# A change to a kernel

A Trainium2 kernel in raw Bass. Each change is traced through the code before it is run; then its result is given, and at the end why.

## The inputs

From the reference program:

~~~python
kernel_name = 'mk_gnn_resnorm_d2_gnn_r8_c1e341'
~~~

The reference program's inputs, by name, type and shape:

~~~text
x: float32 [6250, 256]
src: int32 [106250]
dst: int32 [106250]
edge_type_16: int32 [106250]
L0_gnn_relvectors: float32 [16, 256]
L0_gnn_w_ih: float32 [768, 256]
L0_gnn_w_hh: float32 [768, 256]
L0_gnn_b_ih: float32 [768]
L0_gnn_b_hh: float32 [768]
L1_gnn_W: float32 [256, 256]
~~~

## The kernel

This version passes the check below. Parts that the changes do not touch are left out, as marked.

~~~python
from contextlib import ExitStack
import concourse.bass as bass
from concourse import mybir
F32, BF16, F16, I32 = mybir.dt.float32, mybir.dt.bfloat16, mybir.dt.float16, mybir.dt.int32
ALU, ACT = mybir.AluOpType, mybir.ActivationFunctionType
AX_X = mybir.AxisListType.X
N, D, E, R = 6250, 256, 106250, 16
P = 128
NT = -(-N // P)
LAST = N - (NT - 1) * P
B = NT + 1
C = 832
# ... lines 13 to 16 left out
H = 8
NG = C // H
J = NG + NT - 1
S = 4
SC = 2 * H
KC = -(-C // P)
KROWS = [min(P, C - k * P) for k in range(KC)]
W0 = D + R
RS = W0 + R
FG = 7
U = 4
FIRST = 2 * U
BD = 30
BEFORE = 12
G3 = 3 * D
CH = 4
G = C // CH
H1 = 4
S1 = 4
NG1 = G // H1
J1 = NG1 + NT - 1
SUB = 16
RND = C // SUB
PB = 8
NB = G // PB
LOOPED = NB // U * U
THIRDS = NB // U
EARLY = (NT - 1) // U * U - 2 * U
ACT_TILES = 5 * FG
BANKS1 = (0, 1, 3, 4)
# ... lines 47 to 57 stand in the diff
    def value(self):
        return self.base + self.k
    def add(self, ins):
        ins.then_inc(self.sem, 1)
        self.k += 1
    def enter(self, i, per):
        self.first, self.per = self.value(), per
        self.base, self.k = i * per + self.first, 0
    def leave(self, trips):
        assert self.k == self.per, self.k
        self.base, self.k = self.first + trips * self.per, 0
def build(nc, x, src, dst, etype, rel, w_ih, w_hh, b_ih, b_hh, w1, out, table0, gdram, xpd):
    ctx = ExitStack()
    with ctx:
        def sb(name, shape, dt=F32):
            return ctx.enter_context(nc.sbuf_tensor(name, shape, dt))
        def sem(name):
            return ctx.enter_context(nc.semaphore(name))
        ps = ctx.enter_context(nc.psum_tensor("ps", [P, 8, 512], F32))
        iota = sb("iota", [P, IO])
        iota_p = sb("iota_p", [P, CH])
        ones_16 = sb("ones_16", [P, P], F16)
        ident = sb("ident", [P, P])
        ones = sb("ones", [P, P])
        neg_half = sb("neg_half", [P, NT])
        zero_bf = sb("zero_bf", [P, P], BF16)
        sums1 = sb("sums1", [P, B * D])
        taken = [0]
# ... lines 86 to 105 left out
        end_a = taken[0]
# ... lines 107 to 109 left out
        begin_b = taken[0]
# ... lines 111 to 113 left out
        end_b = taken[0]
        before = early(P)
        before_16 = early(P, dt=F16)
        xT = early(D)
        dump = early(SUB // 2, B)
# ... lines 119 to 124 stand in the diff
                size = 1
                for d in shape:
# ... lines 127 to 138 left out
        first = again(begin_b, end_b)
# ... lines 140 to 143 left out
        second = again(0, 3 * C)
# ... lines 145 to 151 left out
        g0, g1, cum, off, dif, sq = (planned(CH, B) for _ in range(6))
        past1 = planned(CH, J1)
        colrep1 = planned(CH, P)
        node_t1 = planned(CH * J1)
        grp1 = planned(CH * J1)
        grp_m1 = planned(CH * J1)
        permuted = again(0, end_a)
        def perm_buffers(part):
            return [(part(PB, P, dt=F16), part(PB, G, dt=F16), part(PB, P, dt=F16), part(PB, P, dt=F16))
# ... lines 161 to 166 stand in the diff
        b32 = sb("b32", [P, C])
        m16 = sb("m16", [P, C], F16)
        n16 = sb("n16", [P, C], F16)
        n_end = sb("n_end", [P, CH])
        m_end = sb("m_end", [P, CH])
        marks_n = sb("marks_n", [P, 2, G], F16)
        marks_m = sb("marks_m", [P, P], F16)
        col1 = sb("col1", [P, 3, CH])
        upto1 = sb("upto1", [P, CH])
# ... lines 176 to 178 left out
        deg_rs = sb("deg_rs", [P, NT])
# ... lines 180 to 188 left out
        steps_v = (steps_i[0:1, 0:(J + 2) * 5], steps_i[32:33, :])
        steps0 = steps_v[0].rearrange("p (j w) -> p j w", w=5)
        steps1 = steps_v[1].rearrange("p (j w) -> p j w", w=2)
        free_i, free1_i = steps_i[64:65, 0:P], steps_i[64:65, P:P + CH * NG1]
        node_p1 = sb("node_p1", [P, CH * J1 + 4])
        tkey = sb("tkey", [P, C])
# ... lines 195 to 197 left out
        sums0 = sb("sums0", [P, B * W0])
        wT = sb("wT", [P, 2, 2, G3])
        w1T = sb("w1T", [P, 2, D])
# ... lines 201 to 203 left out
        bias = sb("bias", [P, 4 * D])
        xt = sb("xt", [P, 2, D])
        at1 = [S1 * H1 * D]
        def late(*shape, dt=F32):
            size = 1
            for d in shape:
                size *= d
            words = size * (4 if dt in (F32, I32) else 2) // 4
            view = rows[:, at1[0]:at1[0] + words]
            at1[0] += words
            assert at1[0] <= (S * H + 1) * RS - R
            view = view if dt == F32 else view.bitcast(dt)
# ... lines 216 to 236 stand in the diff
            return [sem(f"{name}{n}") for n in range(2)]
        s_const, s_zero, s_pad, s_edges = sem("s_const"), sem("s_zero"), sem("s_pad"), sem("s_edges")
        s_w, s_brow = sem("s_w"), sem("s_brow")
        s_v = sem("s_v")
        s_sort = sem("s_sort")
        s_ones = sem("s_ones")
        s_wtr, s_wcp, s_bias_mm, s_bias = sem("s_wtr"), sem("s_wcp"), sem("s_bias_mm"), sem("s_bias")
        s_flag_in, s_flag_mm, s_flag, s_nat = sem("s_flag_in"), sem("s_flag_mm"), sem("s_flag"), sem("s_nat")
        s_cnt, s_cnt_mm, s_pos, s_stage = (sem(n) for n in ("s_cnt", "s_cnt_mm", "s_pos", "s_stage"))
        s_pay0, s_sign0, s_cnt_un, s_cnt_un_mm = sem("s_pay0"), sem("s_sign0"), sem("s_cnt_un"), sem("s_cnt_un_mm")
# ... lines 247 to 253 stand in the diff
        s_marks, s_marks_mm = sem("s_marks"), sem("s_marks_mm")
        s_grp, s_free = map(per_layer, ("s_grp", "s_free"))
        s_upto, s_upto_mm = sem("s_upto"), sem("s_upto_mm")
        s_chunk, s_past, s_plan_mm, s_plan_rd = sem("s_chunk"), sem("s_past"), sem("s_plan_mm"), sem("s_plan_rd")
        s_exp = sem("s_exp")
        s_rows = [sem(f"s_rows{k}") for k in range(S * H)]
# ... lines 260 to 272 stand in the diff
                    for c in range(2):
# ... lines 274 to 279 left out
        def _(sp):
# ... lines 281 to 303 left out
            def groups(n, table, count, ring, h, steps):
# ... lines 305 to 307 left out
                with sp.Fori(0, count // ring - 1) as i:
                    for s in range(ring):
                        done = sp.value_load(table[0:1, bass.ds(i * ring + s, 1)], min_val=1, max_val=steps)
                        sp.wait_ge(s_mm[n], done)
                        sp.sem_inc(s_free[n], 1)
                        arrived(n, i + (s + 2) // ring, (s + 2) % ring, h)
# ... lines 314 to 342 stand in the diff
                             sums1[0:rws, bass.ds(t * D, tiles * D)].rearrange("p (s d) -> p s d", d=D)
                             ).then_inc(s_ost, 16)
            with sp.Fori(0, ACT_TILES // FG) as i:
                sp.wait_ge(s_o, i * FG + FG)
                put(i * FG, FG, P)
            sp.wait_ge(s_od, FG)
            put(ACT_TILES, FG, P)
# ... lines 350 to 356 stand in the diff
            Q = nc.gpsimd
            Q.memset(src_i, PAD_KEY).then_inc(s_pad, 1)
            Q.memset(dst_i, PAD_KEY).then_inc(s_pad, 1)
            Q.memset(next_i, PAD_KEY).then_inc(s_pad, 1)
# ... lines 361 to 416 left out
            def gather(n, source, ring, h, stride, known):
# ... lines 418 to 427 left out
                with pool.Fori(0, C // width // 2) as i:
                    for p in range(2):
                        pool.wait_ge(s_ids[n], i * 2 + (p + 1))
                        for s in range(ring):
# ... lines 432 to 435 left out
                            for k in range(h):
                                at = (s * h + k) * stride
                                pool.indirect_dma_start(
                                    rows[:, at:at + D], None, source,
# ... lines 440 to 452 stand in the diff
                Q.tensor_tensor(rs_all[:, a:z], ve_all[:, a:z], neg_half[:, 0:z - a], ALU.pow).then_inc(s_root, 1)
                pool.wait_ge(s_root, q + 1)
                Q.tensor_tensor(mean_all[:, a:z], mean_all[:, a:z], rs_all[:, a:z], ALU.mult).then_inc(s_shift, 1)
        @block.vector
        def _(dve):
# ... lines 458 to 460 left out
            def note(ins):
                order[0].add(ins)
            def settle():
                dve.wait_ge(order[0].sem, order[0].value())
            def step(ins):
                note(ins)
                settle()
# ... lines 468 to 563 left out
            def one_hot(out_ap, keys, count, width):
                return V.tensor_tensor(
                    out_ap, ps[:, 6, 0:width].rearrange("p (a v) -> p a v", a=1).to_broadcast([P, count, width]),
                    keys.rearrange("p (k a) -> p k a", a=1).to_broadcast([P, count, width]), ALU.is_equal)
            def hots(j, h, tiles, load=None):
# ... lines 569 to 579 left out
                V.tensor_tensor(
                    rows[:, bass.ds(dest, H * RS)].rearrange("p (k w) -> p k w", w=RS)[:, :, 0:R],
                    ps[:, 6, 0:R].rearrange("p (a v) -> p a v", a=1).to_broadcast([P, H, R]),
# ... lines 583 to 593 stand in the diff
                        hots(j, j, tiles_of(j))
                before_loop = own.value()
                with dve.Fori(first // U, last // U) as i:
                    if noted:
                        own.base, own.k = (i - first // U) * noted + before_loop, 0
                    tiles = tiles_of(i * U + 2)
                    for u in range(U):
                        j, h = i * U + u, u % 2
                        if task:
                            task(i - first // U, u)
# ... lines 604 to 615 stand in the diff
                    assert own.k == noted
                    own.base, own.k = before_loop + (last - first) // U * noted, 0
            def walk_second(first, last, body, task=None, done=None):
# ... lines 619 to 676 left out
            def counting(r, h):
# ... lines 678 to 689 stand in the diff
                                   ps[:, 4:6, 0:SUB // 2 * B]))
# ... lines 691 to 723 left out
            def plan_second():
# ... lines 725 to 744 left out
                dve.sem_inc(s_past, 1)
                floor_of(n_end[0:NT, :], col1[0:NT, 2, :], P)
                step(V.scalar_tensor_tensor(m_end[0:NT, :], n_end[0:NT, :], -float(P), col1[0:NT, 2, :],
                                            ALU.mult, ALU.add))
# ... lines 749 to 759 stand in the diff
                step(V.reduce_sum(upto1[0:NG1, :], past1[0:NG1], axis=AX_X))
# ... lines 761 to 763 left out
                                            ALU.mult, ALU.add))
# ... lines 765 to 780 stand in the diff
                        q = u // every
                        slot = bufs[q % 2]
                        at = i * per + (g * NB + first + q)
                        dve.wait_ge(s_pp, at + 1)
                        one_hot(slot[0], m16[:, bass.ds(at * PB, PB)], PB, P).then_inc(s_pm, 1)
                        one_hot(slot[1], n16[:, bass.ds(at * PB, PB)], PB, G).then_inc(s_pm, 1)
                return task
# ... lines 788 to 794 left out
            def extract(g, scratch):
                part = slice(g * G, (g + 1) * G)
# ... lines 797 to 807 stand in the diff
                dve.sem_inc(s_tix, G // (S1 * H1) + (1 if g == CH - 1 else 0))
            def gates(t, k):
                dve.wait_ge(s_gi, t + 1)
                dve.wait_ge(s_gx[k], (t - k) * 16 + 32)
                V.tensor_tensor(gate[:, k, :], ps[:, 3, :], xpl[:, k, 0:2 * D], ALU.add).then_inc(s_sum_rz, 1)
                V.tensor_tensor(tA, ps[:, 4, 0:D], bias[:, 2 * D:3 * D], ALU.add).then_inc(s_sum_n, 1)
            def candidate(t, k):
                dve.wait_ge(s_rz, t + 1)
# ... lines 816 to 847 stand in the diff
                                            ALU.mult, ALU.add))
# ... lines 849 to 967 left out
            dve.wait_ge(s_xps[0], (NT - 1) * 8 + 32)
            dve.wait_ge(s_xps[1], (NT - 1) * 8 + 16)
# ... lines 970 to 997 stand in the diff
                    walk_second(at, at + NG1, U)
                    walk_second(at + NG1, at + NG1 + EARLY, 5 * U, done=0)
# ... lines 1000 to 1006 stand in the diff
                walk_second(at + U, at + 2 * U, U)
# ... lines 1008 to 1021 left out
        def _(act):
# ... lines 1023 to 1086 left out
            def values(at, slot):
                act.wait_ge(s_pm, at * 2 + 2)
                for dest, numbers in ((slot[2], a32), (slot[3], b32)):
# ... lines 1090 to 1105 stand in the diff
                    act.wait_ge(s_gi, t)
                A.copy(redT, ps[:, 2, 0:D]).then_inc(s_redT, 1)
            def open_gates(t, k):
                act.wait_ge(s_sum_rz, t + 2)
                A.activation(gate[:, k, :], gate[:, k, :], ACT.Tanh, scale=0.5).then_inc(s_rz, 1)
            def tanh_of(t):
                act.wait_ge(s_t2, t + 1)
                A.activation(nn, tA, ACT.Tanh).then_inc(s_n, 1)
            def node_over(t):
# ... lines 1115 to 1153 stand in the diff
                        values(i * 2 + (g * NB + p), perm1[p])
            act.wait_ge(s_shift, 1)
            with act.Fori(0, ACT_TILES // FG) as i:
                for s in range(FG):
                    part = sums1[:, bass.ds(i * (FG * D) + s * D, D)]
# ... lines 1159 to 1161 left out
        def _(pe):
# ... lines 1163 to 1212 left out
            def walk(first, last, beside=None):
                with pe.Fori(first // U, last // U) as i:
                    for u in range(U):
                        walk_step(0, W0, i * U + u, u)
                        if beside:
                            beside(i - first // U, u)
            def walk_second(first, last, body, beside=None):
                with pe.Fori(0, (last - first) // body) as i:
                    for u in range(body):
                        walk_step(1, D, i * body + (first + u), u)
                        if beside:
                            beside(i, u)
# ... lines 1225 to 1280 left out
            def batch(at, slot):
                pe.wait_ge(s_pv, at * (2 * PB) + 2 * PB)
                for k in range(PB):
                    for w in range(2):
                        last = M.matmul(ps[:, 7, w * G:(w + 1) * G], slot[2 + w][:, k, :], slot[1][:, k, :],
                                        start=False, stop=False)
                last.then_inc(s_pp, 1)
            def begin_chunk(g):
                if g:
                    pe.wait_ge(s_ext, g)
                clear(7, 2 * G)
# ... lines 1292 to 1309 stand in the diff
                last.then_inc(s_rt, 1)
            def inputs(t):
                pe.wait_ge(s_redT, t + 1)
                pe.wait_ge(s_sum_rz, t + 1)
                pe.wait_ge(s_sum_n, t + 1)
                for c in range(2):
                    M.matmul(ps[:, 3, :], redT[:, c * P:c * P + P], wT[:, 0, c, 0:2 * D], start=(c == 0), stop=(c == 1))
                for c in range(2):
# ... lines 1318 to 1345 stand in the diff
            plan()
# ... lines 1347 to 1366 left out
            at += RND - XP - U
# ... lines 1368 to 1409 stand in the diff
                    walk_second(at, at + J1, 5 * U)
# ... lines 1411 to 1444 left out
~~~

## The check

Each version is built for the chip and then run in the instruction-level simulator with its race detector on. The run must end, and the outputs must be finite and agree with the reference within bounds. A version can fail by a data race, a semaphore race, a deadlock, NaN or inf, wrong values, a read of memory that it has not written, or a refusal by the build. The simulator fills memory that was never written with NaN and refuses most reads of bytes that still belong to an earlier tile.

## Change 1, to the kernel above

~~~diff
--- before.py
+++ after.py
@@ -47,11 +47,19 @@
 XB = RND // U * 2
 XP = (NT - 1 - XB) // 2 * U
 IO = max(J, G)
+WIN = FIRST + 2 * RND
+OWN_A = 19
+OWN_B = 1 + -(-(NT - 1 - OWN_A) // FG)
+W8 = 2 * U
+LAST_ROOTS = ((40, 4), (44, 2), (46, 2), (48, 1))
+LAST_NODES = {40: (36,), 41: (37,), 42: (38,), 43: (39,), 44: (40,), 45: (41, 42), 46: (43, 44), 47: (45,), 48: (46,),
+              49: (47, 48)}
+GUESS = 0x5f3759df
 MAGIC = 1.5 * 2.0 ** 23
 EPS = 1e-5
-assert NG1 + NT - 1 == J1 and ACT_TILES <= EARLY and S == S1 == U and NB - THIRDS * U == 2 and (J1 - (3 * THIRDS + 2) * U) % (5 * U) == 0 and NT % 2 == 1 and NT % FG == 0 and NG % (2 * S) == 0 and C % (2 * SC) == 0 and J % U == 0 and J1 % U == 0
+assert NG1 + NT - 1 == J1 and ACT_TILES <= EARLY and S == S1 == U and NB - THIRDS * U == 2 and WIN + 2 * U + 4 * W8 == J and 2 + 4 * 6 == NB and WIN % U == 0 and (J1 - (3 * THIRDS + 2) * U) % (5 * U) == 0 and NT % 2 == 1 and NT % FG == 0 and NG % (2 * S) == 0 and C % (2 * SC) == 0 and J % U == 0 and J1 % U == 0
 assert C * P >= E and C % (S * H) == 0 and RND % U == 0 and SUB % CH == 0 and NG1 % S1 == 0 and G % PB == 0
-assert FIRST + 2 * RND + LOOPED <= J and B * SUB <= 1024
+assert NG + NT - 1 + 6 < WIN + NT and B * SUB <= 1024
 class Count:
     def __init__(self, sem):
         self.sem, self.base, self.k = sem, 0, 0
@@ -119,6 +127,7 @@
         ttyp = early(C, dt=BF16)
         past_by = early(B)
         signs0 = early(B - BD + 1)
+        assert end_b + 2 * W0 + D <= taken[0] - (B - BD + 1) - B - C // 2 and end_a + 2 * G3 + 3 * D + 64 <= begin_b
         def again(first, last):
             at = [first]
             def part(*shape, dt=F32):
@@ -161,6 +170,18 @@
                     for _ in range(2)]
         perm0 = perm_buffers(permuted)
         xp = again(end_a, end_a + 2 * C)(2, G3)
+        beside = again(end_a, end_b)
+        xpl = beside(2, G3)
+        tA, nn, dy = beside(D), beside(D), beside(D)
+        st, mv = beside(6), beside(U, 2)
+        var4, half4, sq4, root4 = (beside(U) for _ in range(4))
+        beside = again(begin_b, end_b)
+        gate = beside(2, 2 * D)
+        ycT, yc, g_out = beside(D), beside(U, D), beside(2, D)
+        beside = again(end_b, end_b + 2 * W0 + D)
+        red, redT = beside(2, W0), beside(D)
+        cnT = again(taken[0], B * D)(P)[0:R, :]
+        deg_half, deg_sq, deg_root = (again(begin_b + 64 * k, begin_b + 64 * k + NT)(NT) for k in range(3))
         stage_i = sb("stage_i", [P, 2, SC], I32)
         stage_v = sb("stage_v", [P, 2, SC, 2])
         a32 = sb("a32", [P, C])
@@ -216,21 +237,11 @@
             if len(shape) == 2:
                 view = view.rearrange("p (a b) -> p a b", a=shape[0])
             return view
-        gate = late(2, 2 * D)
-        red = late(2, W0)
-        yc = late(2, D)
-        xpl = late(2, G3)
-        tA, nn, redT, ycT, dy = late(D), late(D), late(D), late(D), late(D)
-        cnT = late(P)[0:R, :]
-        at1[0] = S1 * H1 * D
         perm1 = perm_buffers(late)
         scratch1 = late(2 * G)
         at1[0] = S1 * H1 * D
         st_all, mv_all = late(U, 6), late(U, 2)
         ve_all, mean_all, rs_all = late(NT), late(NT), late(NT)
-        st = sb("st", [P, 2, 6])
-        mv = sb("mv", [P, 2, 2])
-        ve = sb("ve", [P, NT])
         rs = sb("rs", [P, NT])
         rd = sb("rd", [P, NT])
         def per_layer(name):
@@ -247,7 +258,7 @@
         s_tidx, s_tix, s_sums0 = sem("s_tidx"), sem("s_tix"), sem("s_sums0")
         s_slot = [sem(f"s_slot_{k}") for k in range(SC)]
         s_table = sem("s_table")
-        s_deg_oh, s_deg_mm, s_deg1, s_degr = sem("s_deg_oh"), sem("s_deg_mm"), sem("s_deg1"), sem("s_degr")
+        s_deg_oh, s_deg_mm, s_own = sem("s_deg_oh"), sem("s_deg_mm"), per_layer("s_own")
         s_before, s_degc, s_tot, s_seen = sem("s_before"), sem("s_degc"), sem("s_tot"), sem("s_seen")
         s_o2, s_run, s_prod, s_part = sem("s_o2"), sem("s_run"), sem("s_prod"), sem("s_part")
         s_pm, s_pv, s_pp, s_ext = sem("s_pm"), sem("s_pv"), sem("s_pp"), sem("s_ext")
@@ -260,13 +271,21 @@
         s_ids, s_oh, s_mm, s_acc = map(per_layer, ("s_ids", "s_oh", "s_mm", "s_acc"))
         s_go = sem("s_go")
         s_vgo = sem("s_vgo")
-        s_x, s_xps, s_gx, s_gst, s_ost = per_layer("s_xin"), per_layer("s_xps"), per_layer("s_gx"), sem("s_gst"), sem("s_ost")
+        s_x, s_xps, s_gx, s_gst, s_ost = per_layer("s_xin"), per_layer("s_xps"), per_layer("s_gx"), per_layer("s_gst"), sem("s_ost")
         s_xtr, s_xT, s_xp, s_xpv = sem("s_xtr"), sem("s_xT"), sem("s_xp"), sem("s_xpv")
         s_var, s_root, s_shift, s_od = sem("s_var"), sem("s_root"), sem("s_shift"), sem("s_od")
         s_redc, s_cn, s_cnT, s_rt, s_redT = (sem(n) for n in ("s_redc", "s_cn", "s_cnT", "s_rt", "s_redT"))
         s_gi, s_sum_rz, s_sum_n, s_rz, s_t2, s_n = (sem(n) for n in ("s_gi", "s_sum_rz", "s_sum_n", "s_rz", "s_t2", "s_n"))
-        s_y, s_ve, s_rs, s_yc, s_ct, s_ycT = (sem(n) for n in ("s_y", "s_ve", "s_rs", "s_yc", "s_ct", "s_ycT"))
+        s_y, s_ve, s_yc, s_ct, s_ycT = (sem(n) for n in ("s_y", "s_ve", "s_yc", "s_ct", "s_ycT"))
         s_rd, s_h, s_gev, s_x1, s_o = (sem(n) for n in ("s_rd", "s_h", "s_gev", "s_x1", "s_o"))
+        def batch_at(i, u):
+            if u < 0 or u % U == U - 1:
+                return None
+            q = 2 + u // U * (U - 1) + u % U
+            return i * (2 * U - 2) + q, q % 2
+        def group_of(t):
+            return t // U if t < LAST_ROOTS[1][0] else next(
+                LAST_ROOTS[0][0] // U + k for k, (a, n) in enumerate(LAST_ROOTS) if a <= t < a + n)
         def weight_tiles():
             for a in range(2):
                 for k in range(G3 // P):
@@ -314,29 +333,21 @@
                 for s in range(2, ring):
                     arrived(n, count // ring - 1, s, h)
             groups(0, free_i, NG, S, H, J)
-            def load_node(t, k, rws):
-                sp.dma_start(xt[0:rws, k, :], x[bass.ds(t * P, rws), :]).then_inc(s_gx[k], 16)
-                sp.dma_start(xpl[0:rws, k, :], xpd[bass.ds(t * P, rws), :]).then_inc(s_gx[k], 16)
-            def store_g(t, rws):
-                sp.wait_ge(s_gev, t + 2)
-                sp.dma_start(gdram[bass.ds(t * P, rws), :], sums1[0:rws, bass.ds(t * D, D)]).then_inc(s_gst, 16)
+            def own_rows(t, tiles, rws):
+                sp.dma_start(sums1[0:rws, t * D:(t + tiles) * D].rearrange("p (s d) -> p s d", d=D),
+                             gdram[t * P:t * P + rws + (tiles - 1) * P, :].rearrange("(s p) d -> p s d", p=rws)
+                             ).then_inc(s_own[t >= OWN_A], 16)
+            sp.wait_ge(s_pp, NB + 2)
             for k in range(2):
-                sp.wait_ge(s_xps[k], (NT + 1 - k) // 2 * 16 + 16)
-            sp.wait_ge(s_xtr, NT)
-            sp.wait_ge(s_mm[0], J)
-            load_node(0, 0, P)
-            load_node(1, 1, P)
-            with sp.Fori(0, NT // 2 - 1) as i:
-                for k in range(2):
-                    sp.wait_ge(s_t2, i * 2 + (k + 1))
-                    sp.wait_ge(s_y, i * 2 + (k + 1))
-                    load_node(i * 2 + (k + 2), k, P)
-                    store_g(i * 2 + k, P)
-            sp.wait_ge(s_t2, NT - 2)
-            sp.wait_ge(s_y, NT - 2)
-            load_node(NT - 1, 0, LAST)
-            for t in range(NT - 3, NT):
-                store_g(t, P if t < NT - 1 else LAST)
+                sp.wait_ge(s_gst[k], (OWN_A + 1 - k) // 2 * 16)
+            own_rows(0, OWN_A // 2, P)
+            own_rows(OWN_A // 2, OWN_A - OWN_A // 2, P)
+            for k in range(2):
+                sp.wait_ge(s_gst[k], (NT + 1 - k) // 2 * 16)
+            sp.wait_ge(s_sums0, 2)
+            for t in range(OWN_A, NT - 1, FG):
+                own_rows(t, min(FG, NT - 1 - t), P)
+            own_rows(NT - 1, 1, LAST)
             groups(1, free1_i, CH * NG1, S1, H1, CH * J1)
             def put(t, tiles, rws):
                 sp.dma_start(out[bass.ds(t * P, rws + (tiles - 1) * P), :].rearrange("(s p) d -> p s d", p=rws),
@@ -350,7 +361,6 @@
             sp.wait_ge(s_od, NT - ACT_TILES)
             put(NT - FG, FG - 1, P)
             put(NT - 1, 1, LAST)
-            sp.wait_ge(s_gst, NT * 16)
             sp.wait_ge(s_ost, (NT // FG + 1) * 16)
         @block.gpsimd
         def _(pool):
@@ -440,13 +450,9 @@
                                     bass.IndirectOffsetOnAxis(ap=ids[:, p, s * h + k:s * h + k + 1], axis=0)
                                 ).then_inc(s_rows[s * h + k], 16)
             gather(0, x[:, :], S, H, RS, s_tidx)
-            pool.wait_ge(s_deg1, 1)
-            Q.tensor_tensor(deg_rs[:, :], deg_rs[:, :], neg_half[:, :], ALU.pow).then_inc(s_degr, 1)
-            with pool.Fori(0, NT) as t:
-                pool.wait_ge(s_ve, t + 1)
-                Q.tensor_tensor(rs[:, bass.ds(t, 1)], ve[:, bass.ds(t, 1)], neg_half[:, 0:1],
-                                ALU.pow).then_inc(s_rs, 1)
-            pool.wait_ge(s_gst, NT * 16)
+            pool.wait_ge(s_ids[0], C // (S * H) + 1)
+            for k in range(2):
+                pool.wait_ge(s_gst[k], (NT + 1 - k) // 2 * 16)
             gather(1, gdram[:, :], S1, H1, D, s_tix)
             for q, (a, z) in enumerate(((0, EARLY), (EARLY, NT))):
                 pool.wait_ge(s_var, q + 1)
@@ -583,11 +589,16 @@
                     ttyp[:, bass.ds(tiles, H)].rearrange("p (k a) -> p k a", a=1).to_broadcast([P, H, R]),
                     ALU.is_equal).then_inc(s_oh[0], 1)
                 return loaded
-            def walk(first, last, task=None, late=None, after=None, noted=0):
-                def sums_at(j):
-                    return dve.value_load(steps_v[0][0:1, bass.ds(j * 5, 1)], min_val=0, max_val=NT * W0)
-                def tiles_of(j):
-                    return dve.value_load(steps_v[0][0:1, bass.ds(j * 5 + 1, 1)], min_val=0, max_val=C - H)
+            def sums_at(j):
+                return dve.value_load(steps_v[0][0:1, bass.ds(j * 5, 1)], min_val=0, max_val=NT * W0)
+            def tiles_of(j):
+                return dve.value_load(steps_v[0][0:1, bass.ds(j * 5 + 1, 1)], min_val=0, max_val=C - H)
+            def evict(j, h, at):
+                dve.wait_ge(s_mm[0], j + 1)
+                dve.wait_ge(s_acc[0], j + 2)
+                dest = sums0[:, bass.ds(at, W0)]
+                V.tensor_tensor(dest, dest, ps[:, h, 0:W0], ALU.add).then_inc(s_acc[0], 1)
+            def walk(first, last, task=None, after=None, noted=0):
                 if first == 0:
                     dve.sem_inc(s_acc[0], 2)
                     for j in range(2):
@@ -604,12 +615,7 @@
                         at = hots(j + 2, (u + 2) % U, tiles, lambda: sums_at(j))
                         if u < U - 1:
                             tiles = tiles_of(j + 3)
-                        dve.wait_ge(s_mm[0], j + 1)
-                        dve.wait_ge(s_acc[0], j + 2)
-                        dest = sums0[:, bass.ds(at, W0)]
-                        V.tensor_tensor(dest, dest, ps[:, h, 0:W0], ALU.add).then_inc(s_acc[0], 1)
-                        if late:
-                            late(i - first // U, u)
+                        evict(j, h, at)
                     if after:
                         after(i - first // U)
                 if noted:
@@ -678,12 +684,21 @@
                 dve.wait_ge(s_deg_mm, r + 1)
                 round_hots(oh_lo[:, h], lo1, r, P).then_inc(s_deg_oh, 1)
                 round_hots(oh_hi[:, h], hi1, r, B).then_inc(s_deg_oh, 1)
+            def roots(dest, value, half, sq, root, sign):
+                step(V.tensor_scalar(sq.bitcast(I32), value.bitcast(I32), 1, None, ALU.logical_shift_right))
+                step(V.tensor_scalar(root.bitcast(I32), sq.bitcast(I32), -1.0, float(GUESS), ALU.mult, ALU.add))
+                for k in range(3):
+                    step(V.tensor_tensor(sq, root, root, ALU.mult))
+                    step(V.tensor_tensor(sq, sq, half, ALU.mult))
+                    step(V.scalar_tensor_tensor(dest if k == 2 else root, sq, 1.5, root, sign, ALU.mult))
             def first_places():
                 dve.wait_ge(s_deg_mm, RND + 3)
                 step(V.tensor_copy(degc, ps[:, 4:6, 0:SUB // 2 * B]))
                 dve.sem_inc(s_degc, 1)
                 step(V.reduce_sum(deg_rs[:, :], degc.rearrange("p a (s b) -> p b (a s)", b=B)[:, 0:NT, :], axis=AX_X))
-                V.tensor_scalar(deg_rs[:, :], deg_rs[:, :], 1.0, None, ALU.add).then_inc(s_deg1, 1)
+                step(V.tensor_scalar(deg_rs[:, :], deg_rs[:, :], 1.0, None, ALU.add))
+                step(V.tensor_scalar(deg_half, deg_rs[:, :], -0.5, None, ALU.mult))
+                roots(deg_rs[:, :], deg_rs[:, :], deg_half, deg_sq, deg_root, ALU.add)
                 step(V.memset(z1, 0.0))
                 dve.wait_ge(s_tot, 1)
                 step(V.tensor_copy(tot.rearrange("p g i b -> p (g i b)").rearrange("p (a w) -> p a w", a=2),
@@ -749,11 +764,11 @@
                 for g in range(CH):
                     note(V.tensor_scalar(n_end[0:NT, g:g + 1], n_end[0:NT, g:g + 1], float(g * G), None, ALU.subtract))
                 dve.wait_ge(s_plan_mm, 2)
-                note(V.tensor_copy(node_t1, ps[:, 2, 0:CH * J1]))
-                note(V.tensor_scalar(node_p1[:, 0:CH * J1], ps[:, 2, 0:CH * J1], float(P), None, ALU.mult))
+                note(V.tensor_copy(node_t1, ps[:, 5, 0:CH * J1]))
+                note(V.tensor_scalar(node_p1[:, 0:CH * J1], ps[:, 5, 0:CH * J1], float(P), None, ALU.mult))
                 for g in range(CH):
                     part = slice(g * J1, (g + 1) * J1)
-                    step(V.scalar_tensor_tensor(grp1[:, part], ps[:, 3, part], float(g * NG1), iota[:, 0:J1],
+                    step(V.scalar_tensor_tensor(grp1[:, part], ps[:, 7, part], float(g * NG1), iota[:, 0:J1],
                                                 ALU.add, ALU.add))
                     step(V.tensor_scalar(grp1[:, part], grp1[:, part], float(g * NG1 + NG1 - 1), None, ALU.min))
                     step(V.tensor_scalar(past1[0:NG1, g, :], grp1[0:NG1, part], iota_p[0:NG1, g:g + 1], None, ALU.is_le))
@@ -765,16 +780,14 @@
                 dve.wait_ge(s_upto_mm, 2)
                 for g in range(CH):
                     part = slice(g * NG1, (g + 1) * NG1)
-                    note(V.tensor_scalar(free1_i[:, part], ps[64:65, 2, part], float(g * J1), None, ALU.add))
+                    note(V.tensor_scalar(free1_i[:, part], ps[64:65, 5, part], float(g * J1), None, ALU.add))
                 settle()
                 dve.sem_inc(s_plan_rd, 1)
-            def permute(g, q, bufs):
-                slot = bufs[q % 2]
-                at = g * NB + q
-                dve.wait_ge(s_pp, at + 1)
-                columns = bass.ds(at * PB, PB)
-                one_hot(slot[0], m16[:, columns], PB, P).then_inc(s_pm, 1)
-                one_hot(slot[1], n16[:, columns], PB, G).then_inc(s_pm, 1)
+            def offset_hots(q, slot):
+                dve.wait_ge(s_pp, q + 1)
+                one_hot(perm0[slot][0], m16[:, bass.ds(q * PB, PB)], PB, P).then_inc(s_pm, 1)
+            def bucket_hots(q, slot):
+                one_hot(perm0[slot][1], n16[:, bass.ds(q * PB, PB)], PB, G).then_inc(s_pm, 1)
             def permute_in(g, first, bufs, every, per):
                 def task(i, u):
                     if u % every == 0:
@@ -797,11 +810,12 @@
                 hb, lo = scratch[:, 0:G], scratch[:, G:2 * G]
                 dve.wait_ge(s_pp, (g + 1) * NB + 2)
                 dve.wait_ge(s_marks_mm, g + 1)
+                bank = 2 if g else 0
                 step(V.tensor_scalar(hb, ps[:, 7, G:2 * G], -(P - 1) / 2, 1.0 / P, ALU.add, ALU.mult))
                 step(V.tensor_scalar(hb, hb, MAGIC, None, ALU.add))
                 step(V.tensor_scalar(hb, hb, MAGIC, None, ALU.subtract))
                 step(V.scalar_tensor_tensor(lo, hb, -float(P), ps[:, 7, G:2 * G], ALU.mult, ALU.add))
-                note(V.scalar_tensor_tensor(tkey[:, part], ps[:, 2, 0:G], float(P), lo, ALU.mult, ALU.add))
+                note(V.scalar_tensor_tensor(tkey[:, part], ps[:, bank, 0:G], float(P), lo, ALU.mult, ALU.add))
                 step(V.scalar_tensor_tensor(hb, ps[:, 7, 0:G], 8.0, hb, ALU.mult, ALU.add))
                 step(V.tensor_copy(tidx[:, part], hb))
                 dve.sem_inc(s_ext, 1)
@@ -816,32 +830,41 @@
                 step(V.scalar_tensor_tensor(nn, gate[:, k, 0:D], 1.0, xpl[:, k, 2 * D:G3], ALU.add, ALU.mult))
                 dve.wait_ge(s_sum_n, t + 2)
                 V.tensor_tensor(tA, tA, nn, ALU.add).then_inc(s_t2, 1)
-            def blend(t, k):
+            def blend(t, k, m):
                 dve.wait_ge(s_n, t + 1)
+                if not isinstance(t, int) or t:
+                    dve.wait_ge(s_yc, t)
                 step(V.tensor_tensor(dy, xt[:, k, :], nn, ALU.subtract))
                 step(V.scalar_tensor_tensor(dy, gate[:, k, D:2 * D], 1.0, dy, ALU.subtract, ALU.mult))
                 V.scalar_tensor_tensor(dy, dy, 0.25, xt[:, k, :], ALU.mult, ALU.add).then_inc(s_y, 1)
                 dve.wait_ge(s_y, t + 1)
-                step(V.bn_stats(st[:, k, :], dy))
+                step(V.bn_stats(st, dy))
                 dve.sem_inc(s_vgo, 1)
-                step(V.bn_aggr(mv[:, k, :], st[:, k, :]))
-                V.tensor_scalar(ve[:, bass.ds(t, 1)], mv[:, k, 1:2], EPS / 4, None, ALU.add).then_inc(s_ve, 1)
-                V.tensor_scalar(yc[:, k, :], dy, mv[:, k, 0:1], None, ALU.subtract).then_inc(s_yc, 1)
-            def scale_node(t, k):
-                dve.wait_ge(s_rs, t + 1)
-                V.tensor_tensor(rd[:, bass.ds(t, 1)], rs[:, bass.ds(t, 1)], deg_rs[:, bass.ds(t, 1)],
-                                ALU.mult).then_inc(s_rd, 1)
-                dve.wait_ge(s_yc, t + 1)
-                V.tensor_scalar(sums0[:, bass.ds(t * W0, D)], yc[:, k, :], rs[:, bass.ds(t, 1)], None,
-                                ALU.mult).then_inc(s_x1, 1)
-            def node(t, k, more=True):
-                blend(t, k)
-                if more:
-                    gates(t + 1, 1 - k)
-                scale_node(t, k)
-                if more:
-                    candidate(t + 1, 1 - k)
-            NODE_STEPS = 5
+                V.bn_aggr(mv[:, m, :], st).then_inc(s_ve, 1)
+            def node_roots(t, m, tiles):
+                dve.wait_ge(s_ve, t + tiles)
+                part = slice(0, tiles)
+                note(V.tensor_scalar(var4[:, part], mv[:, m:m + tiles, 1], EPS / 4, None, ALU.add))
+                step(V.tensor_scalar(half4[:, part], mv[:, m:m + tiles, 1], EPS / 4, 0.5, ALU.add, ALU.mult))
+                dest = rs[:, bass.ds(t, tiles)]
+                roots(dest, var4[:, part], half4[:, part], sq4[:, part], root4[:, part], ALU.subtract)
+                V.tensor_tensor(rd[:, bass.ds(t, tiles)], dest, deg_rs[:, bass.ds(t, tiles)], ALU.mult).then_inc(s_rd, 1)
+            def node_beside(t, u, tiles, now=None, more=True):
+                j = t + WIN
+                at = hots(j + 2, (u + 2) % U, tiles, lambda: sums_at(j))
+                tiles = tiles_of(j + 3) if more else None
+                candidate(t, u % 2)
+                if now is not None:
+                    offset_hots(*now)
+                blend(t, u % 2, u % U)
+                evict(j, u % 2, at)
+                if now is not None:
+                    bucket_hots(*now)
+                if u % U == U - 1:
+                    node_roots(t - (U - 1), 0, U)
+                gates(t + 1, (u + 1) % 2)
+                return tiles
+            NODE_NOTES = 4 * W8 + 2 * 13
             def whole(t):
                 part = sums1[:, bass.ds(t * D, D)]
                 note(V.scalar_tensor_tensor(part, part, deg_rs[:, bass.ds(t, 1)], sums0[:, bass.ds(t * W0, D)],
@@ -970,28 +993,36 @@
             split_places()
             plan_second()
             dve.sem_inc(s_pp, 2)
-            walk(at, at + LOOPED, late=permute_in(0, 0, perm0, 1, U))
-            at += LOOPED
-            for q in range(LOOPED, NB):
-                permute(0, q, perm0)
             mark(0)
-            walk(at, J)
-            dve.wait_ge(s_acc[0], J + 2)
-            extract(0, ttyp.bitcast(F32))
             gates(0, 0)
-            candidate(0, 0)
-            dve.wait_ge(s_degr, 1)
-            with dve.Fori(0, NT // 2) as i:
-                own.enter(i, 2 * NODE_STEPS)
-                for k in range(2):
-                    node(i * 2 + k, k)
-            own.leave(NT // 2)
-            node(NT - 1, 0, False)
+            tiles = tiles_of(WIN + 2)
+            for u in range(U):
+                tiles = node_beside(u, u, tiles, (u, u) if u < 2 else None, u < U - 1)
+            with dve.Fori(0, 4) as i:
+                own.enter(i, NODE_NOTES)
+                tiles = tiles_of(i * W8 + (WIN + U + 2))
+                for u in range(W8):
+                    tiles = node_beside(i * W8 + (U + u), u, tiles, batch_at(i, u), u < W8 - 1)
+            own.leave(4)
+            tiles = tiles_of(WIN + U + 4 * W8 + 2)
+            for u in range(U):
+                tiles = node_beside(U + 4 * W8 + u, u, tiles, None, u < U - 1)
+            for t in range(J - WIN, NT):
+                candidate(t, t % 2)
+                blend(t, t % 2, t % U)
+                if t == J - WIN:
+                    dve.wait_ge(s_acc[0], J + 2)
+                    extract(0, ttyp.bitcast(F32))
+                for first, tiles in LAST_ROOTS:
+                    if first + tiles - 1 == t:
+                        node_roots(first, first % U, tiles)
+                if t < NT - 1:
+                    gates(t + 1, (t + 1) % 2)
             settle()
-            note(V.memset(sums1[:, NT * D:B * D], 0.0))
-            settle()
-            dve.wait_ge(s_gev, NT + 1)
+            step(V.memset(sums1[:, (NT - 1) * D:B * D], 0.0))
+            dve.sem_inc(s_sums0, 1)
             dve.wait_ge(s_x1, NT)
+            dve.wait_ge(s_own[0], 2 * 16)
             for g in range(CH):
                 at = g * J1
                 if g == CH - 1:
@@ -1000,7 +1031,12 @@
                     publish()
                     walk_second(at + NG1 + EARLY, at + J1, 2 * U, done=EARLY)
                     break
-                walk_second(at, at + THIRDS * 3 * U, 3 * U, permute_in(g + 1, 0, perm1, 3, U))
+                if g == 0:
+                    walk_second(at, at + 3 * U, 3 * U, permute_in(1, 0, perm1, 3, U))
+                    dve.wait_ge(s_own[1], OWN_B * 16)
+                    walk_second(at + 3 * U, at + THIRDS * 3 * U, 3 * U, permute_in(1, U, perm1, 3, U))
+                else:
+                    walk_second(at, at + THIRDS * 3 * U, 3 * U, permute_in(g + 1, 0, perm1, 3, U))
                 at += THIRDS * 3 * U
                 walk_second(at, at + U, U, permute_in(g + 1, THIRDS * U, perm1, 2, 2))
                 mark(g + 1)
@@ -1090,16 +1126,20 @@
                     for k in range(PB):
                         A.activation(dest[:, k, :], slot[0][:, k, :], ACT.Identity,
                                      scale=numbers[:, bass.ds(at * PB + k, 1)]).then_inc(s_pv, 1)
-            with act.Fori(0, NB // 2) as i:
-                for p in range(2):
-                    values(i * 2 + p, perm0[p])
+            def scaled(at, slot, w):
+                bufs = perm0[slot]
+                act.wait_ge(s_pm, at * 2 + 1)
+                for k in range(PB):
+                    A.activation(bufs[2 + w][:, k, :], bufs[0][:, k, :], ACT.Identity,
+                                 scale=(a32, b32)[w][:, bass.ds(at * PB + k, 1)]).then_inc(s_pv, 1)
             def bring(t, k):
                 if not isinstance(t, int) or t > 1:
                     act.wait_ge(s_rt, t - 1)
+                    act.wait_ge(s_acc[0], t + (NG + 2))
                 A.copy(red[:, k, :], sums0[:, bass.ds(t * W0, W0)]).then_inc(s_redc, 1)
             def counts_over(t):
                 act.wait_ge(s_cn, t + 1)
-                A.copy(cnT, ps[0:R, 0, 0:P]).then_inc(s_cnT, 1)
+                A.copy(cnT, ps[0:R, 2, D:D + P]).then_inc(s_cnT, 1)
             def sums_over(t):
                 act.wait_ge(s_rt, t + 1)
                 if not isinstance(t, int) or t:
@@ -1115,39 +1155,86 @@
                 act.wait_ge(s_ct, t + 1)
                 act.wait_ge(s_h, t + 1)
                 A.copy(ycT, ps[:, 5, 0:D]).then_inc(s_ycT, 1)
-            def put_g(t):
+            def load_node(t, k, rws):
+                act.dma_start(xt[0:rws, k, :], x[bass.ds(t * P, rws), :]).then_inc(s_gx[k], 16)
+                act.dma_start(xpl[0:rws, k, :], xpd[bass.ds(t * P, rws), :]).then_inc(s_gx[k], 16)
+            def centre(t, m):
+                act.wait_ge(s_ve, t + 1)
+                if not isinstance(t, int) or t >= U:
+                    act.wait_ge(s_ct, t - (U - 1))
+                    act.wait_ge(s_x1, t - (U - 1))
+                A.activation(yc[:, m, :], dy, ACT.Identity, bias=mv[:, m, 0:1], scale=-1.0).then_inc(s_yc, 1)
+            def put_g(t, m, group, rws):
+                k = m % 2
                 act.wait_ge(s_h, t + 2)
-                act.wait_ge(s_rd, t + 1)
-                A.activation(sums1[:, bass.ds(t * D, D)], ps[:, 7, 0:D], ACT.Identity,
+                act.wait_ge(s_rd, group + 1)
+                if not isinstance(t, int) or t >= 2:
+                    act.wait_ge(s_gst[k], (t - k) * 8)
+                A.activation(g_out[:, k, :], ps[:, 5, D:2 * D], ACT.Identity,
                              scale=rd[:, bass.ds(t, 1)]).then_inc(s_gev, 1)
-            def node(t, k, left):
-                if left > 2:
-                    counts_over(t + 2)
-                node_over(t)
-                if left > 1:
-                    open_gates(t + 1, 1 - k)
-                if left > 2:
-                    sums_over(t + 2)
-                put_g(t)
-                if left > 1:
-                    tanh_of(t + 1)
-                if left > 3:
-                    bring(t + 3, 1 - k)
-            act.wait_ge(s_acc[0], J + 2)
+                A.activation(sums0[:, bass.ds(t * W0, D)], yc[:, m, :], ACT.Identity,
+                             scale=rs[:, bass.ds(t, 1)]).then_inc(s_x1, 1)
+                act.wait_ge(s_gev, t + 2)
+                act.dma_start(gdram[bass.ds(t * P, rws), :], g_out[0:rws, k, :]).then_inc(s_gst[k], 16)
+            def node_beside(t, u, group, now=None, done=True):
+                if done:
+                    node_over(t - U)
+                tanh_of(t)
+                if done:
+                    put_g(t - U, u % U, group, P)
+                counts_over(t + 2)
+                centre(t, u % U)
+                load_node(t + 2, u % 2, P)
+                if now is not None:
+                    scaled(*now, 0)
+                bring(t + 3, (u + 1) % 2)
+                sums_over(t + 2)
+                if now is not None:
+                    scaled(*now, 1)
+                open_gates(t + 1, (u + 1) % 2)
+            act.wait_ge(s_acc[0], WIN + 2)
+            act.wait_ge(s_xp, NT)
             bring(0, 0)
             bring(1, 1)
             counts_over(0)
             sums_over(0)
             counts_over(1)
+            sums_over(1)
+            bring(2, 0)
+            for k in range(2):
+                act.wait_ge(s_xps[k], (NT + 1 - k) // 2 * 16 + 16)
+            act.wait_ge(s_xtr, NT)
+            act.wait_ge(s_past, 2)
+            load_node(0, 0, P)
+            load_node(1, 1, P)
             open_gates(0, 0)
-            bring(2, 0)
-            sums_over(1)
-            tanh_of(0)
-            with act.Fori(0, NT // 2 - 1) as i:
-                for k in range(2):
-                    node(i * 2 + k, k, 4)
-            for t in range(NT - 3, NT):
-                node(t, t % 2, NT - t)
+            for u in range(U):
+                node_beside(u, u, 0, (u, u) if u < 2 else None, False)
+            with act.Fori(0, 4) as i:
+                for u in range(W8):
+                    node_beside(i * W8 + (U + u), u, i * 2 + u // U, batch_at(i, u))
+            for u in range(U):
+                node_beside(U + 4 * W8 + u, u, W8)
+            for t in range(J - WIN, NT):
+                for d in LAST_NODES[t]:
+                    node_over(d)
+                    if d == LAST_NODES[t][0]:
+                        tanh_of(t)
+                    put_g(d, d % U, group_of(d), P)
+                if t < NT - 2:
+                    counts_over(t + 2)
+                centre(t, t % U)
+                if t < NT - 2:
+                    load_node(t + 2, t % 2, P if t < NT - 3 else LAST)
+                if t < NT - 3:
+                    bring(t + 3, (t + 1) % 2)
+                if t < NT - 2:
+                    sums_over(t + 2)
+                if t < NT - 1:
+                    open_gates(t + 1, (t + 1) % 2)
+            for d in LAST_NODES[NT]:
+                node_over(d)
+                put_g(d, d % U, group_of(d), P if d < NT - 1 else LAST)
             for g in range(1, CH):
                 with act.Fori(0, NB // 2) as i:
                     for p in range(2):
@@ -1292,18 +1379,17 @@
             def marks(g):
                 clear(7, 2 * G, False)
                 pe.wait_ge(s_marks, g + 1)
-                M.matmul(ps[:, 2, 0:G], ones_16[0:NT, :], marks_n[0:NT, 0, :], start=True, stop=False)
-                M.matmul(ps[:, 2, 0:G], marks_m[0:NT, :], marks_n[0:NT, 1, :], start=False, stop=True
+                bank = 2 if g else 0
+                M.matmul(ps[:, bank, 0:G], ones_16[0:NT, :], marks_n[0:NT, 0, :], start=True, stop=False)
+                M.matmul(ps[:, bank, 0:G], marks_m[0:NT, :], marks_n[0:NT, 1, :], start=False, stop=True
                          ).then_inc(s_marks_mm, 1)
             def counts_over(t, k):
                 pe.wait_ge(s_redc, t + 1)
                 if not isinstance(t, int) or t:
-                    pe.wait_ge(s_cnT, t)
-                M.transpose(ps[0:R, 0, 0:P], red[:, k, D:W0], ident[:, :]).then_inc(s_cn, 1)
+                    pe.wait_ge(s_redT, t)
+                M.transpose(ps[0:R, 2, D:D + P], red[:, k, D:W0], ident[:, :]).then_inc(s_cn, 1)
             def sums_over(t, k):
                 pe.wait_ge(s_cnT, t + 1)
-                if not isinstance(t, int) or t:
-                    pe.wait_ge(s_redT, t)
                 for c in range(2):
                     M.matmul(ps[:, 2, c * P:c * P + P], red[:, k, c * P:c * P + P], ident[:, :], start=True, stop=False)
                     last = M.matmul(ps[:, 2, c * P:c * P + P], rel_s[:, c * P:c * P + P], cnT, start=False, stop=True)
@@ -1318,28 +1404,32 @@
                     last = M.matmul(ps[:, 4, 0:D], redT[:, c * P:c * P + P], wT[:, 0, c, 2 * D:G3],
                                     start=(c == 0), stop=(c == 1))
                 last.then_inc(s_gi, 1)
-            def node_over(t, k):
+            def node_over(t, m):
                 pe.wait_ge(s_yc, t + 1)
                 pe.wait_ge(s_ycT, t + 1)
+                pe.wait_ge(s_gev, t + 1)
                 for c in range(2):
-                    last = M.transpose(ps[:, 5, c * P:c * P + P], yc[:, k, c * P:c * P + P], ident[:, :])
+                    last = M.transpose(ps[:, 5, c * P:c * P + P], yc[:, m, c * P:c * P + P], ident[:, :])
                 last.then_inc(s_ct, 1)
             def second(t):
                 pe.wait_ge(s_ycT, t + 2)
-                pe.wait_ge(s_gev, t + 1)
                 for c in range(2):
-                    last = M.matmul(ps[:, 7, 0:D], ycT[:, c * P:c * P + P], w1T[:, c, :],
+                    last = M.matmul(ps[:, 5, D:2 * D], ycT[:, c * P:c * P + P], w1T[:, c, :],
                                     start=(c == 0), stop=(c == 1))
                 last.then_inc(s_h, 1)
-            def node(t, k, left):
-                if left > 1:
-                    inputs(t + 1)
-                if left > 2:
-                    counts_over(t + 2, k)
-                node_over(t, k)
-                if left > 2:
-                    sums_over(t + 2, k)
-                second(t)
+            def node_beside(t, u, now=None, done=True):
+                if done:
+                    node_over(t - U, u % U)
+                walk_step(0, W0, t + WIN, u)
+                if done:
+                    second(t - U)
+                counts_over(t + 2, u % 2)
+                inputs(t + 1)
+                sums_over(t + 2, u % 2)
+                if now is not None:
+                    q, slot = now
+                    pe.wait_ge(s_pm, q * 2 + 2)
+                    batch(q, perm0[slot])
             count(s_cnt_un, s_cnt_un_mm)
             expand()
             count(s_cnt, s_cnt_mm)
@@ -1368,42 +1458,48 @@
             walk(at, at + U, placing_last)
             at += U
             hidden(NT - 1)
+            pe.wait_ge(s_xpv, 2 * NT + 2)
+            counts_over(0, 0)
+            sums_over(0, 0)
+            counts_over(1, 1)
+            inputs(0)
+            sums_over(1, 1)
             pe.wait_ge(s_past, 2)
-            M.matmul(ps[:, 2, 0:CH * J1], ones[0:NT, :], past1[0:NT].rearrange("p g j -> p (g j)"),
+            M.matmul(ps[:, 5, 0:CH * J1], ones[0:NT, :], past1[0:NT].rearrange("p g j -> p (g j)"),
                      start=True, stop=True)
             for g in range(CH):
-                last = M.matmul(ps[:, 3, g * J1:(g + 1) * J1], colrep1[0:NT, g, :], past1[0:NT, g, :],
+                last = M.matmul(ps[:, 7, g * J1:(g + 1) * J1], colrep1[0:NT, g, :], past1[0:NT, g, :],
                                 start=True, stop=True)
             last.then_inc(s_plan_mm, 1)
             pe.wait_ge(s_upto, 2)
             for g in range(CH):
-                last = M.matmul(ps[64:65, 2, g * NG1:(g + 1) * NG1], upto1[0:NG1, g:g + 1], ident[0:NG1, 0:NG1],
+                last = M.matmul(ps[64:65, 5, g * NG1:(g + 1) * NG1], upto1[0:NG1, g:g + 1], ident[0:NG1, 0:NG1],
                                 start=True, stop=True)
             last.then_inc(s_upto_mm, 1)
             pe.wait_ge(s_plan_rd, 2)
             begin_chunk(0)
             for u in range(U):
-                walk_step(0, W0, at + u, u)
-                if u:
-                    batch(u - 1, perm0[(u - 1) % 2])
-            walk(at + U, at + LOOPED, lambda i, u: batch(i * U + (U + u - 1), perm0[(u + 1) % 2]))
-            at += LOOPED
-            for q in range(LOOPED - 1, NB):
-                batch(q, perm0[q % 2])
+                node_beside(u, u, (u - 1, u - 1) if 0 < u < 3 else None, False)
+            with pe.Fori(0, 4) as i:
+                for u in range(W8):
+                    node_beside(i * W8 + (U + u), u, batch_at(i, u - 1))
+            for u in range(U):
+                node_beside(U + 4 * W8 + u, u)
+            pe.wait_ge(s_acc[0], J + 2)
             marks(0)
-            walk(at, J)
-            pe.wait_ge(s_ext, 1)
-            counts_over(0, 0)
-            sums_over(0, 0)
-            counts_over(1, 1)
-            sums_over(1, 1)
-            inputs(0)
-            with pe.Fori(0, NT // 2 - 1) as i:
-                for k in range(2):
-                    node(i * 2 + k, k, 4)
-            for t in range(NT - 3, NT):
-                node(t, t % 2, NT - t)
-            pe.wait_ge(s_gev, NT + 1)
+            for t in range(J - WIN, NT):
+                for d in LAST_NODES[t]:
+                    node_over(d, d % U)
+                    second(d)
+                if t < NT - 2:
+                    counts_over(t + 2, t % 2)
+                if t < NT - 1:
+                    inputs(t + 1)
+                if t < NT - 2:
+                    sums_over(t + 2, t % 2)
+            for d in LAST_NODES[NT]:
+                node_over(d, d % U)
+                second(d)
             for g in range(CH):
                 at = g * J1
                 if g == CH - 1:
~~~

### Trace

1. Hunks in order.
- Constants: WIN=8+104=112, OWN_A=19, OWN_B=1+ceil(29/7)=6, W8=8, LAST_ROOTS, LAST_NODES.
- Buffers: gate, red, yc (now 4 slots), xpl, tA, nn, redT, ycT, dy, cnT leave `rows` for spans reached through `again`; st, mv and the root scratch too.
- Semaphores: s_own[2] and s_gst[2] in; s_deg1, s_degr, s_rs out. `batch_at`, `group_of` are new.
- SP: the node loads and g stores go; `own_rows` brings gdram back into sums1.
- Pool: the pow steps go; waits on s_ids[0] and s_gst come in.
- DVE: `evict`, `roots`, `node_roots`, `node_beside`; second-plan reads move to banks 5 and 7; marks(0) is read from bank 0; the tail is new.
- ACT: `scaled`, `load_node`, `centre`, `put_g`, `node_beside`, the tail; counts in bank 2 columns 256:384.
- PE: the matching order; `second` writes bank 5 columns 256:512.

2. Counts. WIN+8+32=152=J. Nodes 0-3, 4-35, 36-39 run beside steps 112-151, and 40-48 in the tail. `batch_at(i,u)` gives q=2,3,4 for u=0,1,2 and 5,6,7 for u=4,5,6, plus 6i, so 2+24=26=NB. PE uses `batch_at(i, u - 1)`, one node later. Slot q%2 holds because 6i is even.

3. DVE counter. `candidate` has 1 step, `blend` 3, `node_roots` 2+2+9=13. Per eight nodes: 32+26 = `4 * W8 + 2 * 13`. The assert in `leave` is met.

4. Is the sign lost? `centre` gives mean-dy. `roots(..., ALU.subtract)` computes (half*r*r-1.5)*r three times, ending at -rsqrt. The products yc*rs and h*rd restore the sign. The degree version uses half=-0.5*deg with add, so it stays positive. The guess does integer arithmetic in fp32; the rounding is at most a few dozen units of a 31-bit pattern, which three refinements absorb.

5. Deadlock, middle node t=20, step j=132. ACT `node_over(16)` needs s_ct 17 from PE `node_over(16)`, which needs s_yc 17, s_ycT 17 and s_gev 17: all come from ACT steps up to 19 (s_ycT and s_gev starting at one, as the old waits also imply). `tanh_of(20)` needs DVE `candidate(20)`, whose s_rz 21 is from ACT step 19. `put_g(16)` needs s_rd 5, given by `node_roots(16..19)` at DVE step 19. `counts_over(22)` needs PE after `second(16)`, released by ycT(16). `centre` needs s_ve 21, posted before `evict`. DVE `evict` needs s_mm 133 from PE. No cycle appears.

6. First trips. `bring(0)` and `bring(1)` run after s_acc 114; node 1 needs 107. `bring(t+3)` waits t+109, which DVE passes before step t+112. ACT `sums_over(1)` wants s_gi 1; PE issues `inputs(0)` before `sums_over(1)`, and it needs only redT(0) and the starting increments. Closed.

7. Tail. LAST_NODES[44]=(40,): group 10, roots at t=43. At 46, node 44 is in group 11, roots at DVE t=45. At 48, node 46 is in group 12, roots at 47. Nodes 47 and 48 come last. yc slots: `centre(48)` waits s_x1 45, and node 44 left in step 46. mv slots 0..3, 0..1, 2..3, 0 match `first % U`.

8. PSUM. Bank 2: PE counts(t) waits s_redT t, sums(t) waits s_cnT t+1, and ACT reads only after s_cn and s_rt. Bank 5: node_over(t) waits ycT t+1 and gev t+1; second(t) waits ycT t+2; put_g waits s_h t+2. So PE and ACT alternate by bank, as the Trainium skill asks when it says to guard PSUM by bank rather than by address. Second plan: bank 5 is rewritten only after s_upto, past the settled DVE reads, and bank 7 is cleared after s_plan_rd. Marks(0) in bank 0 waits s_acc J+2. Earlier users of banks 2, 5 and 7 are partly in left-out lines.

9. Buffer reuse. dy: blend(t+1) waits s_yc t+1. tA: gates(t+1) follows the s_n wait. xt/xpl slot: load(t+2) follows s_ve t+1, after blend's reads. xpl lies on xp, and ACT waits both s_xps totals. g_out: s_gst[k] ≥ (t-k)*8, one DMA in flight per semaphore. perm0: `offset_hots` waits s_pp q+1, so batch q-2 is done.

10. sums1 reload. Tiles 0-18 are 4864 words; two perm0 sets take 4736. Whether end_a reaches 4864 is in left-out lines. s_gst totals are 25*16 and 24*16; s_own[1] gets 5+1 DMAs = 96. The first 12 second-layer steps touch tiles below 19, and DVE waits s_own[0] 32, then s_own[1] 96.

11. Does `own_rows(19..)` write yc while ACT still reads it? For node 48 the order is: g_out activation, yc to sums0 (s_x1), `act.wait_ge(s_gev, t + 2)`, then the DMA. SP waits s_gst and `s_sums0` 2; DVE posts the latter before `dve.wait_ge(s_x1, NT)`. So the last yc read has no semaphore of its own on the path. It is issued ahead of the DMA on the same ACT stream, which then needs a DMA to gdram finished (about 2 µs by the Trainium skill's DMA account) before the write. The overlap cannot occur in time, but a detector that goes strictly by completion edges could report it.

12. Memset of sums1 from 12288 may cover cnT; DVE's wait s_gi 49 in gates(48) follows sums_over(48), the last reader. Closed. deg_half, deg_sq and deg_root lie at begin_b, where `first` also allots; which of those buffers are live then is left out.

13. Pool's gather(1) writes `rows` after all s_gst, which follow every step of walk 0. The s_ids value 27 depends on left-out publishers.

14. Weighing. Counts, signs, banks and waits agree on the printed lines. The riskiest access is the reload over yc; stream order and the s_gst completion stand between, without an s_x1 wait. The forecast leans to a pass, with a data race as the main alternative.

Verdict before the run: it passes the check (chance of passing: 57 in 100).

### Result

The version failed with a data race.

~~~text
RaceCondition: Single-core race (core 0)
WRITE(sums1) without proper synchronization with prior op READ(sums1) which is Activation instruction #1617, but this WRITE is only synchronized with Activation instructions through #1616. The current op is SDMA packets on HWDGE queue of SP (qSPDynamicHW) engines 0,1,2,3,4,5,6,7,8,9,10,11,12,13,14,15 (#29 on engine 0).
Prior Instruction I-14869 : ACT Activation out=[dt.float32@sums0_set+13056:[[13600, 128], [1, 256]]] in=[dt.float32@sums1_set+8768:[[12800, 128], [1, 256]], 0, dt.float32@rs_set+48:[[49, 128], [1, 1]], 0] func=ActivationFunctionType.Identity  update:S[s_x1]++1
Current Instruction I-249 :  SP DMACopy out=[dt.float32@sums1_set+8448:[[12800, 128], [256, 7], [1, 256]]] in=[dt.float32@gdram_set+1081344:[[256, 128], [32768, 7], [1, 256]]] queue=qSPDynamicHW mode=Copy oob_is_err=True cce_op=AluOpType.bypass single_packet=False ant_dge_precooked=True  update:S[s_own1]+=16
~~~

## Trying a fix

Step 11 found this: I-14869 is node 48's `put_g` read of `yc` (sums1+8768, `s_x1`), and I-249 is `own_rows` for tiles 33 to 39 (sums1+8448). SP needs `s_x1` at `NT`, waited once before the `OWN_A` loop, which covers every reload there.

~~~diff
--- before.py
+++ after.py
@@ -346,4 +346,5 @@
                 sp.wait_ge(s_gst[k], (NT + 1 - k) // 2 * 16)
             sp.wait_ge(s_sums0, 2)
+            sp.wait_ge(s_x1, NT)
             for t in range(OWN_A, NT - 1, FG):
                 own_rows(t, min(FG, NT - 1 - t), P)
~~~

`put_g` raises `s_x1` once per node from zero, so 49 is reached only when the last read of `yc` is complete, and the reload then follows it. ACT waits on nothing that SP does in between, so no cycle arises. The remaining risk is a fault that this one hid, in the second layer's early walk over the reloaded sums, in `perm1`, or in left-out lines. A pass is likelier than not. Chance of passing: 85 in 100.

The patched version passed the check.

The pass confirms that the missing edge was the only fault this check reports; the patched version was not run on a chip. The patch cures it. The tiles from 19 to 32 end at element 8448, short of `yc`, so their two reloads now wait for a read that they do not overwrite. By the printed addresses, waiting just before the reload at t = 33 would also do, but it needs a condition in the loop; that was not run.

## Why change 1 failed

A DMA write needs a completion edge from a compute engine's last read of the bytes it overwrites. The check enforces this, and the Trainium skill's PSUM page gives the ground: the sequencer waits for dispatch, not completion, of earlier engine work. Before the change `yc` lay in `rows`, and no reload of `sums1` existed. On a chip. The DMA's roughly 2 µs makes an overlap unlikely, but nothing forbids it (not run).

The trace in hindsight. Step 11 found the pair and wrote that "the last yc read has no semaphore of its own on the path", then dropped it with "The overlap cannot occur in time". That treated a typical DMA latency as an ordering. It also leaned on issue order in the ACT stream, while `act.wait_ge(s_gev, t + 2)` covers only the first of the two activations. Its last sentence, that a detector going by completion edges could report the pair, was right, yet step 14 still forecast a pass.

The printed code was enough: SP's waits before the second group of reloads name `s_gst` and `s_sums0`, and DVE waits for all 49 `s_x1` increments only after it posts `s_sums0`.

The counts that decide the waits hold on recount: 25*16 and 24*16 for `s_gst`, and 6*16 = 96 for `s_own[1]`.

To carry over. When a DMA overwrites a scratch buffer, find the semaphore raised by the buffer's last reader, or by something ordered after that reader's completion, and follow it to a wait before the DMA is issued. A wait on an earlier instruction of the same engine, or an expected latency, is not that edge.
